# Graph attention, then gated relational graph convolution, each with layer norm

A Trainium2 kernel in raw Bass, and a series of changes to it. Each change is traced through the code, then its result is given.

The kernel takes the graphs in groups of four and pipelines the groups over the engines: `run` gives each stage a lag from ORDER, and in each turn an engine calls its stages in the printed order. PE makes the attention products in p_e, turns probabilities and rows, and makes the sums in p_o, p_hg and p_ag; ACT does masks, exponentials, tanh and copies out of PSUM; DVE does scores, residuals and statistics; Pool does the norms; SP moves data. The weight product of mix_weights is made once in p_hg[:, 0] and copied by ACT into w_both, which gates uses for every group. A ones column in x_all makes the attend matmuls also give the softmax denominators, in column P of p_o. Counting semaphores order all of it, and a runtime test at the end enters a slower general path if adj holds anything but 0 and 1.

## The inputs

The reference program's inputs, by name, type and shape:

~~~text
x: float32 [64, 128, 128]
adj: int32 [64, 128, 128]
nodemask: float32 [64, 128]
L0_gnn_a_0: float32 [128, 1]
L0_gnn_a_1: float32 [128, 1]
L0_gnn_a_2: float32 [128, 1]
L0_gnn_a_3: float32 [128, 1]
L1_gnn_W_fwd: float32 [128, 128]
L1_gnn_W_bwd: float32 [128, 128]
L1_gnn_W_loop: float32 [128, 128]
L1_gnn_Wg_fwd: float32 [128, 128]
L1_gnn_Wg_bwd: float32 [128, 128]
L1_gnn_Wg_loop: float32 [128, 128]
L1_gnn_b_fwd: float32 [39, 128]
L1_gnn_b_bwd: float32 [39, 128]
L1_gnn_b_loop: float32 [1, 128]
L1_gnn_bg_fwd: float32 [39, 128]
L1_gnn_bg_bwd: float32 [39, 128]
L1_gnn_bg_loop: float32 [1, 128]
~~~

## The kernel

This version passes the check below.

~~~python
from contextlib import ExitStack
import concourse.bass as bass
from concourse import mybir
ALU = mybir.AluOpType
ACT = mybir.ActivationFunctionType
F32 = mybir.dt.float32
BF16 = mybir.dt.bfloat16
I32 = mybir.dt.int32
AX_X = mybir.AxisListType.X
AX_XY = mybir.AxisListType.XY
P = 128
G = 4
W = G * P
SLOPE = 0.2
EPS = 1e-5
PENALTY = 2.0 ** 120
NEG_INF = -9000000000000000.0
KINDS = 4
RELATIONS = 40
LOOP, FWD, BWD = range(3)
FLOAT_MAX = 3.0e38
AHEAD = 5
ORDER = {
    "tensor": "turn_probs:1 products:0 attend:1 turn_y:2 sums:3 gates:2",
    "scalar": "tanhs:3 turned_probs:1 weigh:-1 relu:0 absent:-1 mask:2 turned_y:2 exp:0",
    "vector": "values:3 centre:2 scores:0 residual1:1 stats1:1 residual2:3 stats2:3",
    "gpsimd": "norm1:1 norm2:3",
    "sync": "load:-5 store:5",
}
def program(nc, x, x_t, adj, a_0, a_all, w, wg_t, b_loop, b_fwd, b_bwd, out):
    n_groups = x.shape[0] // G
    x_v = x.rearrange("(k g) n d -> k n g d", g=G)
    x_t_v = x_t.rearrange("(k g) d n -> k d g n", g=G)
    adj_v = adj.rearrange("(k g) n d -> k n g d", g=G)
    out_v = out.rearrange("(k g) n d -> k n g d", g=G)
    with ExitStack() as ctx:
        def sb(name, shape, dt=F32):
            return ctx.enter_context(nc.sbuf_tensor(name, shape, dt))
        def ps(name, shape, dt=F32):
            return ctx.enter_context(nc.psum_tensor(name, shape, dt))
        def sem(name):
            return ctx.enter_context(nc.semaphore(name))
        warm = sb("warm", [P, P])
        ident = sb("ident", [P, P])
        penalties = sb("penalties", [P, P], BF16)
        mean_row = sb("mean_row", [1, P])
        ones_col = sb("ones_col", [P, 1])
        minus_half = sb("minus_half", [P, G])
        a_col = sb("a_col", [P, 1])
        table_loader = sb("table_loader", [P, 1])
        w_rows = sb("w_rows", [P, 3, P])
        w_mid = sb("w_mid", [P, P])
        wg_s = sb("wg_s", [P, 3, P])
        w_both = sb("w_both", [P, 2 * P])
        w_stats = sb("w_stats", [P, 6])
        w_mean = sb("w_mean", [P, 2])
        b_rows = sb("b_rows", [1, 2 * P])
        x_wide = G * (P + 1)
        inputs = sb("inputs", [P, n_groups * (x_wide + 2 * W)])
        xt_at = n_groups * x_wide
        adj_at = n_groups * (x_wide + W)
        x_all = inputs[:, 0:xt_at].rearrange("p (g d) -> p g d", d=P + 1)
        adj_all = inputs[:, adj_at:adj_at + n_groups * W].bitcast(I32)
        def x_s(g):
            return x_all[:, g * G:(g + 1) * G]
        def xt(g):
            return inputs[:, xt_at + g * W:xt_at + (g + 1) * W].rearrange("p (g d) -> p g d", g=G)
        def adj_s(g, n=1):
            return adj_all[:, g * W:(g + n) * W].rearrange("p (g d) -> p g d", d=P)
        mask = sb("mask", [P, 4 * G, P])
        absent = sb("absent", [P, 4 * G, P], BF16)
        n_pairs = n_groups // 2
        sums = sb("sums", [P, 2, n_pairs + 1])
        sum_rows = sb("sum_rows", [P, 1])
        general = sb("general", [1, 1], I32)
        xat = sb("xat", [P, 2, G, P])
        rel4 = sb("rel4", [P, 2, G, P])
        nscore = sb("nscore", [P, 2, G, P])
        nmax = sb("nmax", [P, 2, G])
        prob = sb("prob", [P, 2, G, P])
        rz = sb("rz", [P, 2, G])
        prob_t = sb("prob_t", [P, 2, G, P])
        res1 = sb("res1", [P, 2, G, P])
        st1 = sb("st1", [P, 2, G, 3])
        rs1 = sb("rs1", [P, 2, 2, G])
        y = sb("y", [P, 4, G, P])
        y_t = sb("y_t", [P, 2, G, P])
        th = sb("th", [P, 2, G, P])
        vals = sb("vals", [P, 2, G, P])
        res2 = sb("res2", [P, 2, G, P])
        st2 = sb("st2", [P, 2, G, 3])
        rs2 = sb("rs2", [P, 2, 2, G])
        cent = sb("cent", [P, G, P])
        out_s = sb("out_s", [P, 2, G, P])
        p_e = ps("p_e", [P, G, P])
        p_ut = ps("p_ut", [P, G, P])
        p_o = ps("p_o", [P, 2, 2, 2 * P])
        p_yt = ps("p_yt", [P, G, P])
        p_hg = ps("p_hg", [P, G, 2, P])
        p_ag = ps("p_ag", [P, G, P])
        table_loaded = sem("table_loaded")
        warm_ready = sem("warm_ready")
        warmed = sem("warmed")
        w_loaded = sem("w_loaded")
        a_loaded = sem("a_loaded")
        b_loaded = sem("b_loaded")
        x_loaded = [sem(f"x_loaded{g}") for g in range(n_groups)]
        xt_loaded = [sem(f"xt_loaded{g}") for g in range(n_groups)]
        adj_loaded = [sem(f"adj_loaded{g}") for g in range(n_groups)]
        stored = [sem(f"stored{i}") for i in range(2)]
        const_done = sem("const_done")
        ident_done = sem("ident_done")
        w_step = sem("w_step")
        w_pe = sem("w_pe")
        w_ready = sem("w_ready")
        sum_done = sem("sum_done")
        general_known = sem("general_known")
        mask_done = sem("mask_done")
        absent_done = sem("absent_done")
        xat_done = sem("xat_done")
        e_done = sem("e_done")
        rel4_done = sem("rel4_done")
        score_done = sem("score_done")
        exp_done = sem("exp_done")
        tu_done = sem("tu_done")
        ut_done = sem("ut_done")
        av_done = sem("av_done")
        rz_done = sem("rz_done")
        r1_done = sem("r1_done")
        st1_done = sem("st1_done")
        var1_done = sem("var1_done")
        rstd1_done = sem("rstd1_done")
        y_done = sem("y_done")
        y3_done = sem("y3_done")
        ty_done = sem("ty_done")
        yt_done = sem("yt_done")
        hg_done = [sem(f"hg_done{h}") for h in range(2)]
        tanh_done = [sem(f"tanh_done{h}") for h in range(2)]
        vals_done = [sem(f"vals_done{h}") for h in range(2)]
        ag_done = [sem(f"ag_done{h}") for h in range(2)]
        r2_done = sem("r2_done")
        st2_done = sem("st2_done")
        var2_done = sem("var2_done")
        rstd2_done = sem("rstd2_done")
        cent_done = sem("cent_done")
        out_done = sem("out_done")
        wait_over = {nc.vector: sem("dve_wait_over"), nc.gpsimd: sem("pool_wait_over"),
                     nc.sync: sem("sp_wait_over")}
        n_graphs = x.shape[0]
        n_rel = [1, b_fwd.shape[0], b_bwd.shape[0]]
        g_adj = sb("g_adj", [P, P], I32)
        g_x = sb("g_x", [P, P])
        g_a = sb("g_a", [P, KINDS])
        g_w = sb("g_w", [P, 3, 2, P])
        g_adjf = sb("g_adjf", [P, 2, P])
        g_xt = sb("g_xt", [P, P])
        g_xa = sb("g_xa", [P, KINDS, P])
        g_fifth = sb("g_fifth", [P, KINDS, P])
        g_leaky = sb("g_leaky", [P, KINDS, P])
        g_is = sb("g_is", [P, KINDS, P], I32)
        g_score = sb("g_score", [P, P])
        g_nmax = sb("g_nmax", [P, 1])
        g_prob = sb("g_prob", [P, P])
        g_z = sb("g_z", [P, 1])
        g_rz = sb("g_rz", [P, 1])
        g_prob_t = sb("g_prob_t", [P, P])
        g_res = sb("g_res", [P, P])
        g_stats = sb("g_stats", [P, 6])
        g_mv = sb("g_mv", [P, 2])
        g_var = sb("g_var", [P, 1])
        g_rstd = sb("g_rstd", [P, 1])
        g_y = sb("g_y", [P, P])
        g_y_t = sb("g_y_t", [P, P])
        g_hg = sb("g_hg", [P, 3, 2, P])
        g_rel = sb("g_rel", [P, 1])
        g_bias, at = [], 0
        for n in n_rel:
            g_bias.append(inputs[:, at:at + n * 2 * P].rearrange("p (r d) -> p r d", d=2 * P))
            at += n * 2 * P
        g_sel = sb("g_sel", [P, P])
        g_h = sb("g_h", [P, P])
        g_g = sb("g_g", [P, P])
        g_tanh = sb("g_tanh", [P, P])
        g_vals = sb("g_vals", [P, P])
        g_acc = sb("g_acc", [P, P])
        g_out = sb("g_out", [P, P])
        first_rel = [1, 2, 2]
        terms = sum(n_rel)
        biases = [b_loop, b_fwd, b_bwd]
        g_a_loaded = sem("g_a_loaded")
        g_w_made = sem("g_w_made")
        g_w_ready = sem("g_w_ready")
        g_loaded = sem("g_loaded")
        g_stored = sem("g_stored")
        g_adjf_ready = sem("g_adjf_ready")
        g_turned = sem("g_turned")
        g_xt_ready = sem("g_xt_ready")
        g_xa_ready = sem("g_xa_ready")
        g_e_made = sem("g_e_made")
        g_attn = sem("g_attn")
        g_score_ready = sem("g_score_ready")
        g_prob_ready = sem("g_prob_ready")
        g_prob_turned = sem("g_prob_turned")
        g_prob_t_ready = sem("g_prob_t_ready")
        g_attended = sem("g_attended")
        g_rz_ready = sem("g_rz_ready")
        g_res_ready = sem("g_res_ready")
        g_stats_ready = sem("g_stats_ready")
        g_mv_ready = sem("g_mv_ready")
        g_var_ready = sem("g_var_ready")
        g_rstd_ready = sem("g_rstd_ready")
        g_y_ready = sem("g_y_ready")
        g_y_turned = sem("g_y_turned")
        g_y_t_ready = sem("g_y_t_ready")
        g_hg_made = sem("g_hg_made")
        g_hg_ready = sem("g_hg_ready")
        g_rel_set = sem("g_rel_set")
        g_bias_loaded = sem("g_bias_loaded")
        g_gate_in = sem("g_gate_in")
        g_tanh_ready = sem("g_tanh_ready")
        g_vals_ready = sem("g_vals_ready")
        g_term_made = sem("g_term_made")
        g_term_added = sem("g_term_added")
        g_out_ready = sem("g_out_ready")
        def each_term(eng, b, f, start=None):
            before = 0
            for direction in (LOOP, FWD, BWD):
                if start is not None:
                    start(b, direction)
                with eng.Fori(0, n_rel[direction]) as j:
                    f(b * terms + before + j, direction, j)
                before += n_rel[direction]
        def general_sync(sp):
            sp.wait_ge(general_known, 1)
            found = sp.value_load(general[0:1, 0:1], min_val=0, max_val=1)
            for k in range(2):
                sp.wait_ge(stored[k], 16 * (n_groups // 2 + k))
            with sp.If(found > 0):
                sp.dma_start(g_a[:], a_all).then_inc(g_a_loaded, 16)
                for direction, of in enumerate(biases):
                    sp.dma_start(g_bias[direction], of.rearrange("(a r) d -> a r d", a=1)
                                 .broadcast_to([P, n_rel[direction], 2 * P])).then_inc(g_bias_loaded, 16)
                with sp.Fori(0, n_graphs) as b:
                    sp.dma_start(g_x[:], x[b]).then_inc(g_loaded, 16)
                    sp.dma_start(g_adj[:], adj[b]).then_inc(g_loaded, 16)
                    sp.wait_ge(g_out_ready, b + 1)
                    sp.dma_start(out[b], g_out[:]).then_inc(g_stored, 16)
                    wait_alone(nc.sync, g_stored, 16 * (b + 1))
            sp.nop()
        def general_pool(pool):
            pool.wait_ge(general_known, 1)
            found = pool.value_load(general[0:1, 0:1], min_val=0, max_val=1)
            with pool.If(found > 0):
                with pool.Fori(0, 2 * n_graphs) as n:
                    wait_alone(nc.gpsimd, g_mv_ready, n + 1)
                    nc.gpsimd.tensor_scalar(g_var[:], g_mv[:, 1:2], EPS, None, ALU.add).then_inc(g_var_ready, 1)
                    pool.wait_ge(g_var_ready, n + 1)
                    nc.gpsimd.tensor_tensor(g_rstd[:], g_var[:], minus_half[:, 0:1], ALU.pow)\
                        .then_inc(g_rstd_ready, 1)
            pool.nop()
        def general_scalar(act):
            act.wait_ge(general_known, 1)
            found = act.value_load(general[0:1, 0:1], min_val=0, max_val=1)
            with act.If(found > 0):
                with act.Fori(0, n_graphs) as b:
                    act.wait_ge(g_score_ready, b + 1)
                    nc.scalar.activation(g_prob[:], g_score[:], ACT.Exp, bias=g_nmax[:], accum_out=g_z[:])\
                        .then_inc(g_prob_ready, 1)
                    def tanh_of_gate(n, direction, j):
                        act.wait_ge(g_gate_in, 3 * (n + 1))
                        nc.scalar.activation(g_tanh[:], g_g[:], ACT.Tanh, scale=0.5).then_inc(g_tanh_ready, 1)
                    each_term(act, b, tanh_of_gate)
            act.nop()
        def general_vector(dve):
            dve.wait_ge(general_known, 1)
            found = dve.value_load(general[0:1, 0:1], min_val=0, max_val=1)
            with dve.If(found > 0):
                dve.wait_ge(g_w_made, 6)
                nc.vector.tensor_copy(g_w[:, LOOP], p_hg[:, 0]).then_inc(g_w_ready, 1)
                nc.vector.tensor_copy(g_w[:, FWD], p_hg[:, 1]).then_inc(g_w_ready, 1)
                nc.vector.tensor_copy(g_w[:, BWD], p_hg[:, 2]).then_inc(g_w_ready, 1)
                dve.wait_ge(g_a_loaded, 16)
                dve.wait_ge(g_bias_loaded, 16 * 3)
                with dve.Fori(0, n_graphs) as b:
                    def stats(n):
                        dve.wait_ge(g_res_ready, n)
                        nc.vector.bn_stats(g_stats[:], g_res[:]).then_inc(g_stats_ready, 1)
                        wait_alone(nc.vector, g_stats_ready, n)
                        nc.vector.bn_aggr(g_mv[:], g_stats[:]).then_inc(g_mv_ready, 1)
                        dve.wait_ge(g_rstd_ready, n)
                    dve.wait_ge(g_loaded, 32 * (b + 1))
                    nc.vector.tensor_copy(g_adjf[:, 0], g_adj[:]).then_inc(g_adjf_ready, 1)
                    dve.wait_ge(g_turned, 2 * (b + 1))
                    nc.vector.tensor_copy(g_xt[:], p_o[:, 1, 0, 0:P]).then_inc(g_xt_ready, 1)
                    nc.vector.tensor_copy(g_adjf[:, 1], p_o[:, 1, 1, 0:P]).then_inc(g_xt_ready, 1)
                    dve.wait_ge(g_xt_ready, 2 * (b + 1))
                    for k in range(KINDS):
                        nc.vector.tensor_scalar(g_xa[:, k], g_xt[:], g_a[:, k:k + 1], None, ALU.mult)\
                            .then_inc(g_xa_ready, 1)
                    dve.wait_ge(g_e_made, b + 1)
                    nc.vector.tensor_scalar(g_fifth[:], p_e[:], SLOPE, None, ALU.mult).then_inc(g_attn, 1)
                    own = 2 + 2 * KINDS + 1
                    dve.wait_ge(g_attn, own * b + 1)
                    nc.vector.tensor_tensor(g_leaky[:], p_e[:], g_fifth[:], ALU.max).then_inc(g_attn, 1)
                    for k in range(KINDS):
                        nc.vector.tensor_scalar(g_is[:, k], g_adjf[:, 0], float(k + 1), None, ALU.is_equal)\
                            .then_inc(g_attn, 1)
                    nc.vector.memset(g_score[:], NEG_INF).then_inc(g_attn, 1)
                    for k in range(KINDS):
                        wait_alone(nc.vector, g_attn, own * b + 3 + KINDS + k)
                        nc.vector.copy_predicated(g_score[:], g_is[:, k], g_leaky[:, k]).then_inc(g_attn, 1)
                    dve.wait_ge(g_attn, own * (b + 1))
                    nc.vector.tensor_reduce(g_nmax[:], g_score[:], AX_X, ALU.max, negate=True)\
                        .then_inc(g_score_ready, 1)
                    dve.wait_ge(g_prob_turned, b + 1)
                    nc.vector.tensor_copy(g_prob_t[:], p_ut[:, 0]).then_inc(g_prob_t_ready, 1)
                    nc.vector.reciprocal(g_rz[:], g_z[:]).then_inc(g_rz_ready, 1)
                    dve.wait_ge(g_rz_ready, b + 1)
                    dve.wait_ge(g_attended, b + 1)
                    nc.vector.scalar_tensor_tensor(out=g_res[:], in0=p_o[:, 0, 0, 0:P], scalar=g_rz[:], in1=g_x[:],
                                                   op0=ALU.mult, op1=ALU.add).then_inc(g_res_ready, 1)
                    stats(2 * b + 1)
                    nc.vector.tensor_scalar(g_y[:], g_res[:], g_mv[:, 0:1], g_rstd[:], ALU.subtract, ALU.mult)\
                        .then_inc(g_y_ready, 1)
                    dve.wait_ge(g_y_turned, b + 1)
                    nc.vector.tensor_copy(g_y_t[:], p_yt[:, 0]).then_inc(g_y_t_ready, 1)
                    dve.wait_ge(g_hg_made, b + 1)
                    nc.vector.tensor_copy(g_hg[:], p_hg[:, 0:3]).then_inc(g_hg_ready, 1)
                    nc.vector.memset(g_acc[:], 0.0).then_inc(g_hg_ready, 1)
                    dve.wait_ge(g_hg_ready, 2 * (b + 1))
                    def set_relation(b, direction):
                        nc.vector.memset(g_rel[:], float(first_rel[direction])).then_inc(g_rel_set, 1)
                    def term(n, direction, j):
                        dve.wait_ge(g_rel_set, n + b * 3 + direction + 1)
                        nc.vector.tensor_scalar(g_sel[:], g_adjf[:, 1 if direction == FWD else 0], g_rel[:], 0.5,
                                                ALU.is_equal, ALU.mult).then_inc(g_gate_in, 1)
                        bias = g_bias[direction][:, bass.ds(j, 1)].rearrange("p a n -> p (a n)")
                        nc.vector.tensor_tensor(g_h[:], g_hg[:, direction, 0], bias[:, 0:P], ALU.add)\
                            .then_inc(g_gate_in, 1)
                        nc.vector.tensor_tensor(g_g[:], g_hg[:, direction, 1], bias[:, P:2 * P], ALU.add)\
                            .then_inc(g_gate_in, 1)
                        dve.wait_ge(g_gate_in, 3 * (n + 1))
                        nc.vector.tensor_scalar(g_rel[:], g_rel[:], 1.0, None, ALU.add).then_inc(g_rel_set, 1)
                        dve.wait_ge(g_tanh_ready, n + 1)
                        nc.vector.scalar_tensor_tensor(out=g_vals[:], in0=g_tanh[:], scalar=1.0, in1=g_h[:],
                                                       op0=ALU.add, op1=ALU.mult).then_inc(g_vals_ready, 1)
                        dve.wait_ge(g_term_made, n + 1)
                        nc.vector.tensor_tensor(g_acc[:], p_ag[:, 0], g_acc[:], ALU.add).then_inc(g_term_added, 1)
                        dve.wait_ge(g_rel_set, n + b * 3 + direction + 2)
                        dve.wait_ge(g_term_added, n + 1)
                    each_term(dve, b, term, set_relation)
                    dve.wait_ge(g_term_added, terms * (b + 1))
                    nc.vector.scalar_tensor_tensor(out=g_res[:], in0=g_acc[:], scalar=0.0, in1=g_y[:],
                                                   op0=ALU.max, op1=ALU.add).then_inc(g_res_ready, 1)
                    stats(2 * b + 2)
                    nc.vector.tensor_scalar(g_out[:], g_res[:], g_mv[:, 0:1], g_rstd[:], ALU.subtract, ALU.mult)\
                        .then_inc(g_out_ready, 1)
            dve.nop()
        def general_tensor(pe):
            pe.wait_ge(general_known, 1)
            found = pe.value_load(general[0:1, 0:1], min_val=0, max_val=1)
            with pe.If(found > 0):
                pe.wait_ge(st2_done, 2 * n_groups)
                for k in range(3):
                    nc.tensor.transpose(p_hg[:, k, 0], w_rows[:, k], ident[:]).then_inc(g_w_made, 1)
                    nc.tensor.matmul(p_hg[:, k, 1], w_rows[:, k], wg_s[:, k], start=True, stop=True)\
                        .then_inc(g_w_made, 1)
                pe.wait_ge(g_w_ready, 3)
                with pe.Fori(0, n_graphs) as b:
                    pe.wait_ge(g_loaded, 32 * (b + 1))
                    nc.tensor.transpose(p_o[:, 1, 0, 0:P], g_x[:], ident[:]).then_inc(g_turned, 1)
                    pe.wait_ge(g_adjf_ready, b + 1)
                    nc.tensor.transpose(p_o[:, 1, 1, 0:P], g_adjf[:, 0], ident[:]).then_inc(g_turned, 1)
                    pe.wait_ge(g_xa_ready, KINDS * (b + 1))
                    for k in range(KINDS):
                        last = nc.tensor.matmul(p_e[:, k], g_xa[:, k], g_xt[:], start=True, stop=True)
                    last.then_inc(g_e_made, 1)
                    pe.wait_ge(g_prob_ready, b + 1)
                    nc.tensor.transpose(p_ut[:, 0], g_prob[:], ident[:]).then_inc(g_prob_turned, 1)
                    pe.wait_ge(g_prob_t_ready, b + 1)
                    nc.tensor.matmul(p_o[:, 0, 0, 0:P], g_prob_t[:], g_x[:], start=True, stop=True).then_inc(g_attended, 1)
                    pe.wait_ge(g_y_ready, b + 1)
                    nc.tensor.transpose(p_yt[:, 0], g_y[:], ident[:]).then_inc(g_y_turned, 1)
                    pe.wait_ge(g_y_t_ready, b + 1)
                    for k in range(3):
                        last = nc.tensor.matmul(p_hg[:, k], g_y_t[:], g_w[:, k], start=True, stop=True)
                    last.then_inc(g_hg_made, 1)
                    def sum_of_relation(n, direction, j):
                        pe.wait_ge(g_vals_ready, n + 1)
                        nc.tensor.matmul(p_ag[:, 0], g_sel[:], g_vals[:], start=True, stop=True)\
                            .then_inc(g_term_made, 1)
                    each_term(pe, b, sum_of_relation)
            pe.nop()
        block = ctx.enter_context(nc.Block())
        def wait_alone(eng, semaphore, value):
            eng.wait_ge(semaphore, value)
            eng.sem_inc(wait_over[eng], 1)
        def half(h):
            return slice(h * G // 2, (h + 1) * G // 2)
        def run(eng, stages):
            steps = [(name, int(lag)) for name, lag in (s.split(":") for s in ORDER[eng].split())]
            assert sorted(stages) == sorted(name for name, _ in steps)
            lags = [lag for _, lag in steps]
            for turn in range(min(lags), n_groups + max(lags)):
                for name, lag in steps:
                    if 0 <= turn - lag < n_groups:
                        stages[name](turn - lag)
        def absents_for(g):
            return g + 1 if g < 2 else g // 2 + 2
        @block.sync
        def _(sp):
            def load(g):
                if g >= AHEAD + 1:
                    sp.wait_ge(e_done, g - AHEAD)
                sp.dma_start(xt(g), x_t_v[g]).then_inc(xt_loaded[g], 16)
                sp.dma_start(adj_s(g), adj_v[g]).then_inc(adj_loaded[g], 16)
                sp.dma_start(x_s(g)[:, :, 0:P], x_v[g]).then_inc(x_loaded[g], 16)
                if g == 1:
                    sp.dma_start(w_rows[:], w.rearrange("k f d -> f k d")).then_inc(w_loaded, 16)
                    sp.dma_start(wg_s[:], wg_t.rearrange("k f e -> f k e")).then_inc(w_loaded, 16)
            def store(g):
                k = g % 2
                if g == n_groups - 1:
                    for h in range(2):
                        sp.wait_ge(out_done, 2 * g + h + 1)
                        sp.dma_start(out_v[g, :, half(h)], out_s[:, k, half(h)]).then_inc(stored[k], 16)
                    return
                sp.wait_ge(out_done, 2 * g + 2)
                sp.dma_start(out_v[g], out_s[:, k]).then_inc(stored[k], 16)
            run("sync", {"load": load, "store": store})
            general_sync(sp)
        @block.gpsimd
        def _(pool):
            nc.gpsimd.memset(ident[:], 0.0).then_inc(const_done, 1)
            nc.gpsimd.memset(penalties[:], 0.0).then_inc(const_done, 1)
            nc.gpsimd.memset(mean_row[:], 1.0 / P).then_inc(const_done, 1)
            nc.gpsimd.memset(ones_col[:], 1.0).then_inc(const_done, 1)
            nc.gpsimd.memset(minus_half[:], -0.5).then_inc(const_done, 1)
            pool.wait_ge(const_done, 2)
            for m, fill in ((ident, 1.0), (penalties, -PENALTY)):
                nc.gpsimd.affine_select(out=m[:], in_=m[:], compare_op=ALU.not_equal, fill=fill, base=0,
                                        pattern=[[-1, P]], channel_multiplier=1).then_inc(ident_done, 1)
            nc.gpsimd.memset(x_all[:, :, P:P + 1], 1.0).then_inc(const_done, 1)
            nc.gpsimd.memset(sums[:, 1, n_pairs:], 0.0).then_inc(const_done, 1)
            pool.wait_ge(const_done, 7)
            def norm1(g):
                k = g % 2
                pool.wait_ge(st1_done, 2 * (g + 1))
                nc.gpsimd.tensor_scalar(rs1[:, k, 0], st1[:, k, :, 2], 1.0 / P, EPS, ALU.mult, ALU.add)\
                    .then_inc(var1_done, 1)
                pool.wait_ge(var1_done, g + 1)
                if g >= 2:
                    pool.wait_ge(y_done, 3 * (g - 1))
                nc.gpsimd.tensor_tensor(rs1[:, k, 1], rs1[:, k, 0], minus_half[:], ALU.pow).then_inc(rstd1_done, 1)
                pool.wait_ge(rstd1_done, g + 1)
                if g >= 4:
                    pool.wait_ge(r2_done, g - 3)
                    pool.wait_ge(ty_done, g - 3)
                nc.gpsimd.tensor_scalar(y[:, g % 4, G - 1], res1[:, k, G - 1], st1[:, k, G - 1, 1:2],
                                        rs1[:, k, 1, G - 1:G], ALU.subtract, ALU.mult).then_inc(y3_done, 1)
            def norm2(g):
                k = g % 2
                pool.wait_ge(st2_done, 2 * (g + 1))
                nc.gpsimd.tensor_scalar(rs2[:, k, 0], st2[:, k, :, 2], 1.0 / P, EPS, ALU.mult, ALU.add)\
                    .then_inc(var2_done, 1)
                if g >= 1:
                    pool.wait_ge(out_done, 2 * g)
                nc.gpsimd.tensor_tensor(cent[:], res2[:, k], st2[:, k, :, 1:2].broadcast_to([P, G, P]),
                                        ALU.subtract).then_inc(cent_done, 1)
                pool.wait_ge(var2_done, g + 1)
                nc.gpsimd.tensor_tensor(rs2[:, k, 1], rs2[:, k, 0], minus_half[:], ALU.pow).then_inc(rstd2_done, 1)
                pool.wait_ge(cent_done, g + 1)
                pool.wait_ge(rstd2_done, g + 1)
                if g >= 2:
                    pool.wait_ge(stored[k], 16 * (g // 2))
                for h in range(2):
                    nc.gpsimd.tensor_tensor(out_s[:, k, half(h)], cent[:, half(h)],
                                            rs2[:, k, 1, half(h), None].broadcast_to([P, G // 2, P]),
                                            ALU.mult).then_inc(out_done, 1)
            run("gpsimd", {"norm1": norm1, "norm2": norm2})
            general_pool(pool)
        @block.scalar
        def _(act):
            def absents(g):
                if g < 2:
                    act.wait_ge(adj_loaded[g], 16)
                    nc.scalar.activation(absent[:, g * G:(g + 1) * G], adj_s(g), ACT.Relu, scale=-1.0, bias=1.0,
                                         accum_out=sums[:, 0, (1 - g) * n_pairs:(1 - g) * n_pairs + 1])\
                        .then_inc(absent_done, 1)
                    return
                if g % 2:
                    return
                for of in (g, g + 1):
                    act.wait_ge(adj_loaded[of], 16)
                if g >= 4:
                    act.wait_ge(e_done, g - 2)
                s = g % 4
                nc.scalar.activation(absent[:, s * G:(s + 2) * G], adj_s(g, 2), ACT.Relu, scale=-1.0, bias=1.0,
                                     accum_out=sums[:, 0, g // 2:g // 2 + 1]).then_inc(absent_done, 1)
            def masks(g):
                if g % 2:
                    return
                for of in (g, g + 1):
                    act.wait_ge(adj_loaded[of], 16)
                if g >= 4:
                    for h in range(2):
                        act.wait_ge(ag_done[h], g - 2)
                s = g % 4
                nc.scalar.activation(mask[:, s * G:(s + 2) * G], adj_s(g, 2), ACT.Relu,
                                     accum_out=sums[:, 1, g // 2:g // 2 + 1]).then_inc(mask_done, 1)
            def weigh(g):
                k = g % 2
                if g == 0:
                    act.wait_ge(a_loaded, 16)
                act.wait_ge(xt_loaded[g], 16)
                if g >= 2:
                    act.wait_ge(e_done, g - 1)
                nc.scalar.activation(xat[:, k], xt(g), ACT.Copy, scale=a_col[:]).then_inc(xat_done, 1)
            def rel(g):
                k = g % 2
                act.wait_ge(e_done, g + 1)
                if g >= 2:
                    act.wait_ge(score_done, G * (g - 1))
                nc.scalar.activation(rel4[:, k], p_e[:], ACT.Relu, scale=1.0 / SLOPE - 1.0).then_inc(rel4_done, 1)
            def exps(g):
                k = g % 2
                if g >= 2:
                    act.wait_ge(tu_done, g - 1)
                for i in range(G):
                    act.wait_ge(score_done, G * g + i + 1)
                    nc.scalar.activation(prob[:, k, i], nscore[:, k, i], ACT.Exp, scale=-1.0,
                                         bias=nmax[:, k, i:i + 1]).then_inc(exp_done, 1)
            def evac_ut(g):
                if g == 0:
                    act.wait_ge(w_pe, 1)
                    nc.scalar.activation(w_both[:, 0:P], p_hg[:, 0, 0], ACT.Copy, scale=0.5).then_inc(w_ready, 1)
                    nc.scalar.activation(w_both[:, P:2 * P], p_hg[:, 0, 1], ACT.Copy).then_inc(w_ready, 1)
                act.wait_ge(tu_done, g + 1)
                if g >= 2:
                    act.wait_ge(av_done, g - 1)
                nc.scalar.activation(prob_t[:, g % 2], p_ut[:], ACT.Copy).then_inc(ut_done, 1)
            def evac_yt(g):
                act.wait_ge(ty_done, g + 1)
                if g >= 2:
                    act.wait_ge(hg_done[1], g - 1)
                nc.scalar.activation(y_t[:, g % 2], p_yt[:], ACT.Copy, bias=1.0).then_inc(yt_done, 1)
            def tanhs(g):
                k = g % 2
                for h in range(2):
                    act.wait_ge(hg_done[h], g + 1)
                    if g >= 2:
                        act.wait_ge(vals_done[h], g - 1)
                    nc.scalar.activation(th[:, k, half(h)], p_hg[:, half(h), 1], ACT.Tanh, scale=0.5)\
                        .then_inc(tanh_done[h], 1)
            nc.scalar.dma_start(a_col[:], a_0).then_inc(a_loaded, 16)
            nc.scalar.dma_start(b_rows[:], b_loop).then_inc(b_loaded, 16)
            act.wait_ge(const_done, 5)
            nc.scalar.activation(table_loader[:], minus_half[:, 0:1], ACT.Exp).then_inc(table_loaded, 1)
            run("scalar", {"weigh": weigh, "turned_probs": evac_ut, "absent": absents, "mask": masks, "relu": rel,
                           "turned_y": evac_yt, "exp": exps, "tanhs": tanhs})
            general_scalar(act)
        @block.vector
        def _(dve):
            nc.vector.memset(warm[:], 0.0).then_inc(warm_ready, 1)
            def prepare_w():
                dve.wait_ge(w_loaded, 16 * 2)
                nc.vector.bn_stats(w_stats[:], w_rows[:, LOOP]).then_inc(w_step, 1)
                dve.wait_ge(w_step, 1)
                nc.vector.bn_aggr(w_mean[:], w_stats[:]).then_inc(w_step, 1)
                dve.wait_ge(w_step, 2)
                nc.vector.tensor_scalar(w_mid[:], w_rows[:, LOOP], w_mean[:, 0:1], None, ALU.subtract)\
                    .then_inc(w_step, 1)
            def scores(g):
                k = g % 2
                dve.wait_ge(rel4_done, g + 1)
                if g >= 2:
                    dve.wait_ge(exp_done, G * (g - 1))
                for i in range(G):
                    nc.vector.tensor_tensor_reduce(nscore[:, k, i], p_e[:, i], rel4[:, k, i], -SLOPE, FLOAT_MAX,
                                                   ALU.add, ALU.min, nmax[:, k, i:i + 1]).then_inc(score_done, 1)
                if g == 0:
                    prepare_w()
            def residual1(g):
                k = g % 2
                dve.wait_ge(av_done, g + 1)
                nc.vector.reciprocal(rz[:, k].rearrange("p (a b) -> p a b", a=2), p_o[:, :, :, P]).then_inc(rz_done, 1)
                dve.wait_ge(rz_done, g + 1)
                if g >= 2:
                    dve.wait_ge(y_done, 3 * (g - 1))
                    dve.wait_ge(y3_done, g - 1)
                for i in range(G):
                    nc.vector.scalar_tensor_tensor(out=res1[:, k, i], in0=p_o[:, i // 2, i % 2, 0:P],
                                                   scalar=rz[:, k, i:i + 1], in1=x_s(g)[:, i, 0:P], op0=ALU.mult,
                                                   op1=ALU.add).then_inc(r1_done, 1)
            def stats1(g):
                k = g % 2
                for h in range(2):
                    dve.wait_ge(r1_done, G * g + 2 * h + 2)
                    nc.vector.bn_stats(st1[:, k, half(h)].rearrange("p a c -> p (a c)"),
                                       res1[:, k, half(h)].rearrange("p a d -> p d a")).then_inc(st1_done, 1)
            def centre(g):
                k = g % 2
                dve.wait_ge(rstd1_done, g + 1)
                dve.wait_ge(st1_done, 2 * (g + 1))
                if g >= 4:
                    dve.wait_ge(r2_done, g - 3)
                    dve.wait_ge(ty_done, g - 3)
                for i in range(G - 1):
                    nc.vector.scalar_tensor_tensor(out=y[:, g % 4, i], in0=res1[:, k, i], scalar=st1[:, k, i, 1:2],
                                                   in1=rs1[:, k, 1, i:i + 1].broadcast_to([P, P]),
                                                   op0=ALU.subtract, op1=ALU.mult).then_inc(y_done, 1)
            def values(g):
                k = g % 2
                for h in range(2):
                    dve.wait_ge(tanh_done[h], g + 1)
                    if g >= 2:
                        dve.wait_ge(ag_done[h], g - 1)
                    nc.vector.scalar_tensor_tensor(out=vals[:, k, half(h)], in0=th[:, k, half(h)], scalar=1.0,
                                                   in1=p_hg[:, half(h), 0], op0=ALU.add, op1=ALU.mult)\
                        .then_inc(vals_done[h], 1)
            def residual2(g):
                dve.wait_ge(ag_done[0], g + 1)
                dve.wait_ge(ag_done[1], g + 1)
                if g >= 2:
                    dve.wait_ge(cent_done, g - 1)
                dve.wait_ge(y_done, 3 * (g + 1))
                dve.wait_ge(y3_done, g + 1)
                nc.vector.scalar_tensor_tensor(out=res2[:, g % 2], in0=p_ag[:], scalar=0.0, in1=y[:, g % 4],
                                               op0=ALU.max, op1=ALU.add).then_inc(r2_done, 1)
            def stats2(g):
                k = g % 2
                dve.wait_ge(r2_done, g + 1)
                for h in range(2):
                    nc.vector.bn_stats(st2[:, k, half(h)].rearrange("p a c -> p (a c)"),
                                       res2[:, k, half(h)].rearrange("p a d -> p d a")).then_inc(st2_done, 1)
            run("vector", {"scores": scores, "residual1": residual1, "stats1": stats1, "centre": centre,
                           "values": values, "residual2": residual2, "stats2": stats2})
            dve.wait_ge(mask_done, n_pairs)
            dve.wait_ge(const_done, 7)
            nc.vector.tensor_reduce(sum_rows[:], sums[:], AX_XY, ALU.add).then_inc(sum_done, 1)
            dve.wait_ge(sum_done, 2)
            nc.vector.tensor_scalar(general[:], p_e[0:1, 0, 0:1], float(x.shape[0] * P * P), None,
                                    ALU.is_gt).then_inc(general_known, 1)
            general_vector(dve)
        @block.tensor
        def _(pe):
            pe.wait_ge(warm_ready, 1)
            for i in range(10):
                nc.tensor.matmul(p_ag[:, 0], warm[:], warm[:], start=True, stop=True).then_inc(warmed, 1)
            pe.wait_ge(ident_done, 2)
            def products(g):
                k, s = g % 2, g % 4
                if g >= 1:
                    pe.wait_ge(score_done, G * g)
                pe.wait_ge(absent_done, absents_for(g))
                nc.tensor.matmul(p_e[:], penalties[:], absent[:, s * G:(s + 1) * G], start=True, stop=False,
                                 skip_group_check=True)
                pe.wait_ge(xat_done, g + 1)
                for i in range(G):
                    last = nc.tensor.matmul(p_e[:, i], xat[:, k, i], xt(g)[:, i], start=False, stop=(i == G - 1),
                                            skip_group_check=True)
                last.then_inc(e_done, 1)
            def mix_weights():
                pe.wait_ge(w_step, 3)
                pe.wait_ge(b_loaded, 16)
                pe.wait_ge(const_done, 7)
                nc.tensor.matmul(p_hg[:, 0], mean_row[:], b_rows[:], start=True, stop=False, skip_group_check=True)
                nc.tensor.matmul(p_hg[:, 0, 0], w_mid[:], ident[:], start=False, stop=False, skip_group_check=True)
                nc.tensor.matmul(p_hg[:, 0, 1], w_mid[:], wg_s[:, LOOP], start=False, stop=True,
                                 skip_group_check=True).then_inc(w_pe, 1)
            def transpose_u(g):
                if g == 0:
                    mix_weights()
                else:
                    pe.wait_ge(ut_done, g)
                for i in range(G):
                    pe.wait_ge(exp_done, G * g + i + 1)
                    last = nc.tensor.transpose(p_ut[:, i], prob[:, g % 2, i], ident[:])
                last.then_inc(tu_done, 1)
            def attend(g):
                pe.wait_ge(ut_done, g + 1)
                pe.wait_ge(x_loaded[g], 16)
                if g >= 1:
                    pe.wait_ge(r1_done, G * g)
                for i in range(G):
                    last = nc.tensor.matmul(p_o[:, i // 2, i % 2, 0:P + 1], prob_t[:, g % 2, i], x_s(g)[:, i],
                                            start=True, stop=True)
                last.then_inc(av_done, 1)
            def transpose_y(g):
                if g >= 1:
                    pe.wait_ge(yt_done, g)
                for i in range(G):
                    if i < G - 1:
                        pe.wait_ge(y_done, 3 * g + i + 1)
                    else:
                        pe.wait_ge(y3_done, g + 1)
                    last = nc.tensor.transpose(p_yt[:, i], y[:, g % 4, i], ident[:])
                last.then_inc(ty_done, 1)
            def gates(g):
                if g == 0:
                    pe.wait_ge(w_ready, 2)
                pe.wait_ge(yt_done, g + 1)
                for h in range(2):
                    if g >= 1:
                        pe.wait_ge(vals_done[h], g)
                    for i in range(2 * h, 2 * h + 2):
                        last = nc.tensor.matmul(p_hg[:, i], y_t[:, g % 2, i], w_both[:], start=True, stop=True)
                    last.then_inc(hg_done[h], 1)
            def neighbours(g):
                s = g % 4
                if g >= 1:
                    pe.wait_ge(r2_done, g)
                pe.wait_ge(mask_done, g // 2 + 1)
                for h in range(2):
                    pe.wait_ge(vals_done[h], g + 1)
                    for i in range(2 * h, 2 * h + 2):
                        last = nc.tensor.matmul(p_ag[:, i], mask[:, s * G + i], vals[:, g % 2, i], start=True, stop=True)
                    last.then_inc(ag_done[h], 1)
            run("tensor", {"turn_probs": transpose_u, "turn_y": transpose_y, "products": products, "attend": attend,
                           "gates": gates, "sums": neighbours})
            pe.wait_ge(sum_done, 1)
            nc.tensor.matmul(p_e[0:1, 0, 0:1], sum_rows[:], ones_col[:], start=True, stop=True)\
                .then_inc(sum_done, 1)
            general_tensor(pe)
def kernel(x, adj, nodemask, L0_gnn_a_0, L0_gnn_a_1, L0_gnn_a_2, L0_gnn_a_3,
           L1_gnn_W_fwd, L1_gnn_W_bwd, L1_gnn_W_loop, L1_gnn_Wg_fwd, L1_gnn_Wg_bwd, L1_gnn_Wg_loop,
           L1_gnn_b_fwd, L1_gnn_b_bwd, L1_gnn_b_loop, L1_gnn_bg_fwd, L1_gnn_bg_bwd, L1_gnn_bg_loop):
    import numpy as np
    import concourse.bacc as bacc
    from concourse.bass_utils import run_bass_kernel_spmd
    def turned(a):
        return np.asarray(a).T
    def b_and_bg(b, bg):
        return np.concatenate([b, bg], axis=1)
    arrays = {
        "x": x, "x_t": np.swapaxes(np.asarray(x), 1, 2), "adj": adj, "a_0": L0_gnn_a_0,
        "a_all": np.concatenate([L0_gnn_a_0, L0_gnn_a_1, L0_gnn_a_2, L0_gnn_a_3], axis=1),
        "w": np.stack([L1_gnn_W_loop, L1_gnn_W_fwd, L1_gnn_W_bwd]),
        "wg_t": np.stack([turned(L1_gnn_Wg_loop), turned(L1_gnn_Wg_fwd), turned(L1_gnn_Wg_bwd)]),
        "b_loop": b_and_bg(L1_gnn_b_loop, L1_gnn_bg_loop),
        "b_fwd": b_and_bg(L1_gnn_b_fwd, L1_gnn_bg_fwd), "b_bwd": b_and_bg(L1_gnn_b_bwd, L1_gnn_bg_bwd),
    }
    arrays = {name: np.ascontiguousarray(a) for name, a in arrays.items()}
    nc = bacc.Bacc("TRN2", target_bir_lowering=False, num_devices=1)
    aps = {name: nc.dram_tensor(name, a.shape, mybir.dt.from_np(a.dtype), kind="ExternalInput").ap()
           for name, a in arrays.items()}
    out = nc.dram_tensor("out", arrays["x"].shape, F32, kind="ExternalOutput").ap()
    program(nc, **aps, out=out)
    r = run_bass_kernel_spmd(nc, [arrays], core_ids=[0])
    return r.results[0]["out"]
~~~

## The check

Each version is built for the chip and then run in the instruction-level simulator with its race detector on. The run must end, and the outputs must be finite and agree with the reference within bounds. A version can fail by a data race (a PSUM bank conflict among them), a semaphore race, a deadlock, NaN or inf, wrong values, a read of memory that it has not written, or a refusal by the build. The simulator fills memory that was never written with NaN and refuses most reads of bytes that still belong to an earlier tile.

## Change 1, to the kernel above

~~~diff
--- before.py
+++ after.py
@@ -540,6 +540,10 @@
                     act.wait_ge(av_done, g - 1)
                 nc.scalar.activation(prob_t[:, g % 2], p_ut[:], ACT.Copy).then_inc(ut_done, 1)
             def evac_yt(g):
+                if g == 0:
+                    act.wait_ge(w_pe, 1)
+                    nc.scalar.activation(w_both[:, 0:P], p_hg[:, 0, 0], ACT.Copy, scale=0.5).then_inc(w_ready, 1)
+                    nc.scalar.activation(w_both[:, P:2 * P], p_hg[:, 0, 1], ACT.Copy).then_inc(w_ready, 1)
                 act.wait_ge(ty_done, g + 1)
                 if g >= 2:
                     act.wait_ge(hg_done[1], g - 1)
~~~

The change makes evac_yt(0) copy p_hg into w_both and raise w_ready twice, and leaves the same lines in evac_ut(0). Two things are to be checked: whether the gates(0) matmuls read w_both and overwrite p_hg only after the copies in evac_yt(0) are done, and whether p_hg[:, 0] still holds the result of mix_weights when evac_yt(0) reads it.

Before its matmuls gates(0) waits with `pe.wait_ge(w_ready, 2)` and `pe.wait_ge(yt_done, g + 1)`. w_ready now climbs to 4, and evac_ut(0) supplies the first two increments a turn earlier, so that wait does not cover the new copies. yt_done is raised by the activation into y_t, which stands behind both new copies on ACT. The Trainium skill's PSUM page says that ScalarE's queue is strict FIFO and that an update attached to an engine instruction fires on completion. With yt_done at 1, w_both is rewritten and p_hg has been read, and only then do the matmuls of gates(0) start.

In the loop p_hg is written by mix_weights, called once from transpose_u(0), and by gates. In turn 2 PE first runs transpose_u(1), products(2), attend(1) and transpose_y(0), which write p_ut, p_e, p_o and p_yt. transpose_y(0) raises the ty_done that evac_yt(0) needs, ahead of gates(0), so no circle forms. w_pe is still 1, p_hg[:, 0] is unchanged, and the second copies store the same values.

Verdict: it passes the check.

Result: the version passed the check.

## Change 2, to the kernel above

~~~diff
--- before.py
+++ after.py
@@ -686,6 +686,8 @@
                     last = nc.tensor.matmul(p_o[:, i // 2, i % 2, 0:P + 1], prob_t[:, g % 2, i], x_s(g)[:, i],
                                             start=True, stop=True)
                 last.then_inc(av_done, 1)
+                if g == 0:
+                    mix_weights()
             def transpose_y(g):
                 if g >= 1:
                     pe.wait_ge(yt_done, g)
~~~

The change adds a call of mix_weights after the matmuls of attend(0) and keeps the call in transpose_u(0). Two things are to be checked: whether the added call writes p_hg[:, 0] only after the copies into w_both in evac_ut(0) have read it, and whether the wait on w_pe is met by the increment it needs when w_pe is raised twice.

attend(0) opens with `pe.wait_ge(ut_done, g + 1)`, a wait for 1. That increment belongs to the activation into prob_t in evac_ut(0), the third activation there, behind the two copies that read p_hg[:, 0, 0] and p_hg[:, 0, 1]. ScalarE's queue is strict FIFO and the increment fires on completion, as the Trainium skill's PSUM page states. Both reads are therefore over before any matmul of attend(0), and the added mix_weights comes after those. Its result is read by nothing: gates(0), later on PE, writes p_hg[:, 0] with `start=True`, which overwrites and does not add.

w_pe now rises to 2. Its one wait is `act.wait_ge(w_pe, 1)` in evac_ut(0), met by the call in transpose_u(0). The second increment needs ut_done at 1, which ACT raises after it has passed that wait, so only the first can release it. The added call's own waits, w_step at 3, b_loaded at 16 and const_done at 7, were already met in the first call, so PE is not held.

Verdict: it passes the check.

Result: the version passed the check.

## Change 3, on top of change 2

~~~diff
--- before.py
+++ after.py
@@ -25,7 +25,7 @@
     "scalar": "tanhs:3 turned_probs:1 weigh:-1 relu:0 absent:-1 mask:2 turned_y:2 exp:0",
     "vector": "values:3 centre:2 scores:0 residual1:1 stats1:1 residual2:3 stats2:3",
     "gpsimd": "norm1:1 norm2:3",
-    "sync": "load:-5 store:5",
+    "sync": "load_scores:-5 load_values:-4 store:5",
 }
 def program(nc, x, x_t, adj, a_0, a_all, w, wg_t, b_loop, b_fwd, b_bwd, out):
     n_groups = x.shape[0] // G
@@ -409,13 +409,14 @@
             return g + 1 if g < 2 else g // 2 + 2
         @block.sync
         def _(sp):
-            def load(g):
+            def load_scores(g):
                 if g >= AHEAD + 1:
                     sp.wait_ge(e_done, g - AHEAD)
                 sp.dma_start(xt(g), x_t_v[g]).then_inc(xt_loaded[g], 16)
                 sp.dma_start(adj_s(g), adj_v[g]).then_inc(adj_loaded[g], 16)
+            def load_values(g):
                 sp.dma_start(x_s(g)[:, :, 0:P], x_v[g]).then_inc(x_loaded[g], 16)
-                if g == 1:
+                if g == 0:
                     sp.dma_start(w_rows[:], w.rearrange("k f d -> f k d")).then_inc(w_loaded, 16)
                     sp.dma_start(wg_s[:], wg_t.rearrange("k f e -> f k e")).then_inc(w_loaded, 16)
             def store(g):
@@ -427,7 +428,7 @@
                     return
                 sp.wait_ge(out_done, 2 * g + 2)
                 sp.dma_start(out_v[g], out_s[:, k]).then_inc(stored[k], 16)
-            run("sync", {"load": load, "store": store})
+            run("sync", {"load_scores": load_scores, "load_values": load_values, "store": store})
             general_sync(sp)
         @block.gpsimd
         def _(pool):
@@ -531,15 +532,15 @@
                     nc.scalar.activation(prob[:, k, i], nscore[:, k, i], ACT.Exp, scale=-1.0,
                                          bias=nmax[:, k, i:i + 1]).then_inc(exp_done, 1)
             def evac_ut(g):
+                act.wait_ge(tu_done, g + 1)
+                if g >= 2:
+                    act.wait_ge(av_done, g - 1)
+                nc.scalar.activation(prob_t[:, g % 2], p_ut[:], ACT.Copy).then_inc(ut_done, 1)
+            def evac_yt(g):
                 if g == 0:
                     act.wait_ge(w_pe, 1)
                     nc.scalar.activation(w_both[:, 0:P], p_hg[:, 0, 0], ACT.Copy, scale=0.5).then_inc(w_ready, 1)
                     nc.scalar.activation(w_both[:, P:2 * P], p_hg[:, 0, 1], ACT.Copy).then_inc(w_ready, 1)
-                act.wait_ge(tu_done, g + 1)
-                if g >= 2:
-                    act.wait_ge(av_done, g - 1)
-                nc.scalar.activation(prob_t[:, g % 2], p_ut[:], ACT.Copy).then_inc(ut_done, 1)
-            def evac_yt(g):
                 act.wait_ge(ty_done, g + 1)
                 if g >= 2:
                     act.wait_ge(hg_done[1], g - 1)
@@ -578,7 +579,7 @@
                 for i in range(G):
                     nc.vector.tensor_tensor_reduce(nscore[:, k, i], p_e[:, i], rel4[:, k, i], -SLOPE, FLOAT_MAX,
                                                    ALU.add, ALU.min, nmax[:, k, i:i + 1]).then_inc(score_done, 1)
-                if g == 0:
+                if g == 1:
                     prepare_w()
             def residual1(g):
                 k = g % 2
@@ -663,15 +664,12 @@
             def mix_weights():
                 pe.wait_ge(w_step, 3)
                 pe.wait_ge(b_loaded, 16)
-                pe.wait_ge(const_done, 7)
                 nc.tensor.matmul(p_hg[:, 0], mean_row[:], b_rows[:], start=True, stop=False, skip_group_check=True)
                 nc.tensor.matmul(p_hg[:, 0, 0], w_mid[:], ident[:], start=False, stop=False, skip_group_check=True)
                 nc.tensor.matmul(p_hg[:, 0, 1], w_mid[:], wg_s[:, LOOP], start=False, stop=True,
                                  skip_group_check=True).then_inc(w_pe, 1)
             def transpose_u(g):
-                if g == 0:
-                    mix_weights()
-                else:
+                if g >= 1:
                     pe.wait_ge(ut_done, g)
                 for i in range(G):
                     pe.wait_ge(exp_done, G * g + i + 1)
@@ -680,6 +678,8 @@
             def attend(g):
                 pe.wait_ge(ut_done, g + 1)
                 pe.wait_ge(x_loaded[g], 16)
+                if g == 0:
+                    pe.wait_ge(const_done, 7)
                 if g >= 1:
                     pe.wait_ge(r1_done, G * g)
                 for i in range(G):
~~~

The change splits load in two, loads the weights one group earlier, runs prepare_w after scores(1), leaves mix_weights only in attend(0), and moves the w_both copies to evac_yt(0) and the const_done wait into attend(0). Two things are to be checked: whether the waits on w_step, w_pe and w_ready can all be met in each engine's new order, and whether mean_row and the ones column of x_all are written before PE reads them.

In turn 1 PE runs transpose_u(0), products(1) and attend(0), while DVE runs scores(1), prepare_w and residual1(0). scores(1) needs rel4_done at 2, which follows products(1), and products(1) now stands ahead of mix_weights on PE. w_loaded reaches 32 from load_values(0), issued in turn -4; SP's first wait is in load_scores(6). w_step thus reaches 3. evac_ut(0) waits only for tu_done, so ut_done reaches 1, attend(0) runs, and mix_weights raises w_pe to 1. In ACT's turn 2 evac_yt(0) takes it and raises w_ready to 2; transpose_y(0) supplies ty_done ahead of gates(0). gates(0), the next writer of p_hg, waits for w_ready at 2 and yt_done at 1.

const_done counts seven Pool memsets, which wait on no other engine: mean_row is the third, the ones column `x_all[:, :, P:P + 1]` the sixth. attend(0) waits for 7 before its first matmul reads the 129 columns of `x_s(g)[:, i]`. mix_weights and every later attend follow that wait on PE, so both buffers are written before they are read.

Verdict: it passes the check.

Result: the version passed the check.

## Change 4, to the kernel above

~~~diff
--- before.py
+++ after.py
@@ -663,7 +663,6 @@
             def mix_weights():
                 pe.wait_ge(w_step, 3)
                 pe.wait_ge(b_loaded, 16)
-                pe.wait_ge(const_done, 7)
                 nc.tensor.matmul(p_hg[:, 0], mean_row[:], b_rows[:], start=True, stop=False, skip_group_check=True)
                 nc.tensor.matmul(p_hg[:, 0, 0], w_mid[:], ident[:], start=False, stop=False, skip_group_check=True)
                 nc.tensor.matmul(p_hg[:, 0, 1], w_mid[:], wg_s[:, LOOP], start=False, stop=True,
~~~

The change removes the wait for const_done to reach 7 from mix_weights. Two things are to be checked: whether the memset of mean_row is ordered before the first matmul of mix_weights by the waits that remain, and whether the memset of x_all[:, :, P:P + 1] is ordered before the attend matmuls that read x_s(g) by the waits that remain.

The memset of mean_row is the third Pool instruction, ahead of both `affine_select` calls. PE holds at `pe.wait_ge(ident_done, 2)` before its loop, and the second increment belongs to the second `affine_select`. The Trainium skill's GPSIMD page has each core take instructions in order, with completion needing all eight cores; the core that owns partition 0 has then finished mean_row. The first matmul of mix_weights stays ordered.

The memset of `x_all[:, :, P:P + 1]` is issued after both `affine_select` calls and gives the sixth increment of const_done, so ident_done does not cover it. attend(0) reads `x_s(g)[:, i]`, 129 columns with the ones column last. It waits for ut_done at 1 and x_loaded[0] at 16. x_loaded[0] covers the DMA into columns 0:P, 128 of them. Behind ut_done stands ACT, whose only Pool wait so far is `act.wait_ge(const_done, 5)`, and DVE waits for const_done only after its loop. No chain reaches the sixth memset, so attend(0)'s first matmul reads inputs unordered against Pool's write: a data race.

Verdict: it fails with a data race.

Result: the version failed with a data race.

~~~text
RaceCondition: Single-core race (core 0)
READ(inputs) without proper synchronization with prior op WRITE(inputs) which is Pool instruction #13, but this READ is only synchronized with Pool instructions through #12.
Prior Instruction I-202 :  PL Memset out=[dt.float32@inputs_set+128:[[24640, 128], [129, 64]]] mode=Const constant=1065353216  update:S[const_done]++1
Current Instruction I-2064 :  PE Matmult wait:S[x_loaded0]>=16 out=[dt.float32@p_o_set:[[1024, 128], [1, 129]]] in=[dt.float32@inputs_set:[[24640, 128], [1, 129]], dt.float32@prob_t_set:[[1024, 128], [1, 128]]] start_tensor_calc=True stop_tensor_calc=True tile_size=(128, 128) tile_position=(0, 0) 
~~~

## Change 5, on top of change 3

~~~diff
--- before.py
+++ after.py
@@ -664,6 +664,7 @@
             def mix_weights():
                 pe.wait_ge(w_step, 3)
                 pe.wait_ge(b_loaded, 16)
+                pe.wait_ge(const_done, 7)
                 nc.tensor.matmul(p_hg[:, 0], mean_row[:], b_rows[:], start=True, stop=False, skip_group_check=True)
                 nc.tensor.matmul(p_hg[:, 0, 0], w_mid[:], ident[:], start=False, stop=False, skip_group_check=True)
                 nc.tensor.matmul(p_hg[:, 0, 1], w_mid[:], wg_s[:, LOOP], start=False, stop=True,
@@ -678,8 +679,6 @@
             def attend(g):
                 pe.wait_ge(ut_done, g + 1)
                 pe.wait_ge(x_loaded[g], 16)
-                if g == 0:
-                    pe.wait_ge(const_done, 7)
                 if g >= 1:
                     pe.wait_ge(r1_done, G * g)
                 for i in range(G):
~~~

The change moves the wait for const_done to reach 7 out of attend(0), where it stood ahead of the matmuls into p_o, and into mix_weights, which attend(0) calls after them. Two things are to be checked: whether mean_row is written before mix_weights reads it, and whether the memset of x_all[:, :, P:P + 1] is ordered before the attend(0) matmuls that read x_s(g).

mean_row is written by the third of the seven memsets that raise const_done. mix_weights now waits for 7 directly before the matmul that reads mean_row, so that read follows the write.

In attend(0) PE waits for ut_done at 1 and x_loaded[0] at 16, issues four matmuls into p_o, and only then calls mix_weights, where const_done is awaited. A wait placed after those matmuls holds back none of them. Each reads `x_s(g)[:, i]`, P + 1 = 129 columns, and column P is written by the sixth memset alone; the DMA behind x_loaded[0] fills 0:P. What PE knows of Pool by then is `pe.wait_ge(ident_done, 2)`, raised by an `affine_select` issued ahead of that memset. ut_done comes from ACT, which has waited for const_done at 5, one short of the sixth. DVE, through scores and prepare_w, has waited on nothing from Pool. The first matmul of attend(0) therefore reads inputs with no order against Pool's memset of the ones column. That column gives the softmax denominators that residual1(0) inverts.

Verdict: it fails with a data race.

Result: the version failed with a data race.

~~~text
RaceCondition: Single-core race (core 0)
READ(inputs) without proper synchronization with prior op WRITE(inputs) which is Pool instruction #13, but this READ is only synchronized with Pool instructions through #12.
Prior Instruction I-202 :  PL Memset out=[dt.float32@inputs_set+128:[[24640, 128], [129, 64]]] mode=Const constant=1065353216  update:S[const_done]++1
Current Instruction I-2059 :  PE Matmult wait:S[x_loaded0]>=16 out=[dt.float32@p_o_set:[[1024, 128], [1, 129]]] in=[dt.float32@inputs_set:[[24640, 128], [1, 129]], dt.float32@prob_t_set:[[1024, 128], [1, 128]]] start_tensor_calc=True stop_tensor_calc=True tile_size=(128, 128) tile_position=(0, 0) 
~~~
